# A change to a kernel

A Trainium2 kernel in raw Bass. Each change is traced through the code before it is run; then its result is given, and at the end why.

## The kernel

This version passes the check below. Parts that the changes do not touch are left out, as marked.

~~~python
from contextlib import ExitStack
import numpy as np
import concourse.bass as bass
from concourse import mybir
F32 = mybir.dt.float32
BF16 = mybir.dt.bfloat16
ALU = mybir.AluOpType
ACT = mybir.ActivationFunctionType
AX = mybir.AxisListType
P = 128
B, GRID, D = 2, 16, 64
N = GRID * GRID
HALF = N // P
NG = HALF * B
H8 = 8
NE = 8
# ... lines 17 to 33 left out
class Columns:
    def __init__(self, blocks):
        self.at, self.size = {}, 0
        for name, n in blocks:
            self.at[name] = (self.size, n)
            self.size += n
    def of(self, tensor, name, rows=P):
        a, n = self.at[name]
        return tensor[0:rows, a:a + n]
CONST = Columns([("ident", P), ("heads", P), ("pairs", P), ("rope", 4 * N),
                 ("fold", D), ("experts", 4 * P), ("before", NE * NE), ("pick", 32)])
W0 = Columns([("lk", P), ("lv", P), ("rk", P), ("rv", P), ("out", P), ("w1", P), ("w2", D), ("b1", 1)])
W1 = Columns([("q", P), ("qs", P), ("k", P), ("ks", P), ("v", P), ("o", 2 * D), ("qb", 1), ("qsb", 1)])
W2 = Columns([("q", 512), ("k", 512), ("v", 512), ("u", 4 * D)])
W3 = Columns([("wr", NE), ("w1", NE * HID2), ("w2", 2 * NE * D), ("b1", 2 * NE), ("g", NE), ("b", NE), ("b2", D)])
W5 = Columns([("wr", B * NE), ("w1", NE * P), ("w2", NE * D), ("b1", NE), ("b2", D)])
WM = Columns([("inu", P), ("cw", 2 * P), ("inz", P), ("xp", 112), ("dtw", P), ("out", D),
# ... lines 51 to 53 left out
def hybrid(nc, x, const, w0, w1, w2, w3, w5, wm, rows, out):
    ctx = ExitStack()
    with ctx:
        def sb(name, shape, dt=F32):
            return ctx.enter_context(nc.sbuf_tensor(name, shape, dt))
        spill = nc.dram_tensor("spill", (B, DS + SG, N), F32, kind="Internal").ap()
        sems = {}
        def sem(name):
            if name not in sems:
                sems[name] = ctx.enter_context(nc.semaphore(name))
            return sems[name]
        cst = sb("cst", [P, CONST.size])
        w0t, w1t, w2t = sb("w0t", [P, W0.size]), sb("w1t", [P, W1.size]), sb("w2t", [P, W2.size])
        w3t, w5t = sb("w3t", [P, W3.size]), sb("w5t", [P, W5.size])
        wmt = [sb(f"wmt{k}", [P, WM.size]) for k in range(2)]
        rowt = sb("rowt", [P, ROWS.size])
        X = sb("X", [P, HALF, B, D])
        Y = sb("Y", [P, HALF, B, D])
        Z = sb("Z", [P, HALF, B, D])
        T2a = sb("T2a", [P, N])
        T2b = sb("T2b", [P, N])
        big = sb("big", [P, 6 * 4096])
        stats = sb("stats", [P, 9, NG, 6])
        mv = sb("mv", [P, 9, NG, 2])
        lnv = sb("lnv", [P, 9, NG])
        rstd = sb("rstd", [P, 9, NG])
        small = sb("small", [P, 512])
        b1e_t = sb("b1e", [P, 2 * NE])
        b1e = b1e_t[:]
        pick_b = sb("pick_b", [P, 32], BF16)
        PS = ctx.enter_context(nc.psum_tensor("PS", [P, 8, 512], F32))
        ident = CONST.of(cst, "ident")
        rope = CONST.of(cst, "rope").rearrange("p (t n) -> p t n", t=4)
        lane_mask = sb("lane_mask", [P, 4])
        edge_heads = (0, 5, 1, 4, 2, 7, 3, 6)
        def row(name):
            n = ROWS.at[name][1]
            return ROWS.of(rowt, name).unsqueeze(1).to_broadcast([P, NG, n])
        def groups(tm):
            return tm[:].rearrange("p a b c -> p (a b) c")
        Xg, Yg, Zg = groups(X), groups(Y), groups(Z)
        def half_tm(tm, a):
# ... lines 96 to 107 stand in the diff
        rowmax = big[:, 2048:2080].rearrange("p (i a) -> p i a", a=2)
        rowsum = big[:, 2080:2112].rearrange("p (i a) -> p i a", a=2)
        rowinv = big[:, 2112:2144].rearrange("p (i a) -> p i a", a=2)
        roped = big[:, 2304:2816].rearrange("p (t n) -> p t n", t=2)
        ropet = big[:, 2816:3840].rearrange("p (t u n) -> p t u n", t=2, u=2)
        qm = big[:, 16384:17408].rearrange("p (k n) -> p k n", k=4)
        vpad = big[:, 6144:7168].rearrange("p (a b h e) -> p a b h e", a=2, b=B, h=H8)
        opad = big[:, 7168:8192].rearrange("p (g n) -> p g n", g=4)
        qs = big[:, 20480:22528].rearrange("p (c b n) -> p c b n", c=4, b=B)
        kT = big[:, 10240:12288].rearrange("p (c b n) -> p c b n", c=4, b=B)
        v2 = big[:, 12288:14336].rearrange("p (a b e) -> p a b e", a=2, b=B)
        oT = big[:, 14336:16384].rearrange("p (c b n) -> p c b n", c=4, b=B)
        hid = big[:, 0:8192].rearrange("p (e b n) -> p e b n", e=16, b=B)
        w1g = big[:, 8192:10240]
        yT = big[:, 10496:12544].rearrange("p (e n) -> p e n", e=4)
        wT = big[0:NE, 12544:13056]
        rt = lambda n, size: big[:, 13312 + n:13312 + n + size]
        hid5 = big[:, 0:4096].rearrange("p (e b n) -> p e b n", e=NE, b=B)
        w2w = big[:, 4096:5120].rearrange("p (b e c) -> p b e c", b=B, e=NE)
        y_bank = (2, 6, 0, 2)
        y_ones, y_b2w = big[0:NE, 5120:5248], small[0:NE, 384:512]
        two = lambda name, shape, dt=F32: [sb(f"{name}{n}", shape, dt) for n in range(2)]
        halves = lambda at, n, inner: [big[:, at + n * t:at + n * (t + 1)].rearrange("p (s n) -> p s n", n=inner)
                                       for t in range(2)]
        bsp = halves(0, (DS - SG) * N, N)
        dbu = big[:, 8192:12288].rearrange("p (g s n) -> p g s n", g=NSG, s=SG)
        hst = halves(12288, SG * N, N) + halves(22528, SG * N, N)
        csp = halves(20480, SG * N, N)
        hc = big[:, 16384:20480].rearrange("p (g s n) -> p g s n", g=NSG, s=SG)
# ... lines 137 to 143 left out
        rest = sb("rest", [64, N])
# ... lines 145 to 148 left out
        half_t, power_t = sb("half_t", [P, 1]), sb("power_t", [P, 1])
        sqs = sb("sqs", [P, HALF, D])
        eps_t, eps2_t, zero_t, quad_t = sb("eps_t", [P, 1]), sb("eps2_t", [P, 1]), sb("zero_t", [P, 1]), sb("quad_t", [P, 8])
# ... lines 152 to 157 left out
        def pair_of(bank, c):
            at = bank + 2 * (c // 2)
            return PS[:, at:at + 2, (c % 2) * N:(c % 2 + 1) * N]
        def layer_loaded(eng, i, s):
            eng.wait_ge(sem(f"ld_wm{(s // 2) % 2}"), i * 16 + 16 * (s // 4 + 1))
        block = ctx.enter_context(nc.Block())
        @block.sync
        def _(sp):
            xin = x.rearrange("b (a r) c d -> (r c) a b d", a=HALF)
            for a in range(HALF):
# ... lines 168 to 174 stand in the diff
            sp.dma_start(w2t[:], w2).then_inc(sem("ld_w2"), 16)
            sp.dma_start(w3t[:], w3).then_inc(sem("ld_w3"), 16)
            for k in range(2):
                sp.dma_start(wmt[k][:], wm[k]).then_inc(sem(f"ld_wm{k}"), 16)
            sp.dma_start(w5t[:], w5).then_inc(sem("ld_w5"), 16)
            for u in range(UNITS):
                n, b = u // 2 + 1, u % 2
                if b == 1 and 2 <= n < NL:
                    sp.wait_ge(sem("m_hid"), 2 * n - 2)
                    sp.dma_start(wmt[n % 2][:], wm[n]).then_inc(sem(f"ld_wm{n % 2}"), 16)
                sp.wait_ge(sem("m_xds"), u + 1)
                sp.dma_start(spill[b], xds[b][SG:DS + 2 * SG, :]).then_inc(sem("st_B"), 16)
                sp.wait_ge(sem("st_B"), 16 * (u + 1))
                for g in range(1, NSG):
                    rows_of = spill[b, SG * (g - 1):SG * g].rearrange("s n -> (s n)")
                    sp.dma_start(bsp[b][:, SG * (g - 1):SG * g].rearrange("p s n -> p (s n)"),
                                 rows_of.partition_broadcast(P)).then_inc(sem(f"ld_B{b}{g}"), 16)
                rows_of = spill[b, DS:DS + SG].rearrange("s n -> (s n)")
                sp.dma_start(csp[b][:].rearrange("p s n -> p (s n)"),
                             rows_of.partition_broadcast(P)).then_inc(sem(f"ld_C{b}"), 16)
            oview = out.rearrange("b (a r) c d -> (r c) a b d", a=HALF)
            for a in range(HALF):
                sp.wait_ge(sem("result"), a + 1)
                sp.dma_start(oview[:, a], Z[:, a]).then_inc(sem("stored"), 16)
            sp.wait_ge(sem("stored"), 16 * HALF)
        @block.tensor
        def _(pe):
            def to_T2(src, dst, ready, count, done):
                pe.wait_ge(sem(ready), count)
                for a in range(HALF):
                    last = pe.transpose(dst[:, a * P:(a + 1) * P], half_tm(src, a), ident)
                last.then_inc(sem(done), 1)
            def by_batch(dst, weights, src):
                for b in range(B):
                    r = slice(64 * b, 64 * b + 64)
                    last = pe.matmul(dst(b), weights(r), src[r], start=True, stop=True)
                return last
            pe.wait_ge(sem("ld_x"), 16 * HALF)
# ... lines 213 to 247 stand in the diff
            pe.wait_ge(sem("f0_relu"), 1)
            for a in range(HALF):
                for b in range(B):
                    g = a * B + b
                    last = pe.matmul(PS[:, 4, g * D:(g + 1) * D], mlp_hid[:, b, a * P:(a + 1) * P],
                                     W0.of(w0t, "w2"), start=True, stop=True)
            last.then_inc(sem("f0_y"), 1)
            to_T2(X, PS[:, 3, 0:N], "ln_out", 2, "turned")
            pe.wait_ge(sem("g_stats"), 1)
            pe.matmul(PS[:, 6, 0:2], CONST.of(cst, "pairs"), mv[:, 8, 0, 0:2], start=True, stop=True).then_inc(
# ... lines 258 to 260 left out
            for t, name in enumerate(("q", "qs", "k", "ks")):
                last = pe.matmul(PS[:, t // 2, (t % 2) * N:(t % 2 + 1) * N], W1.of(w1t, name), T2a[:],
# ... lines 263 to 265 left out
            for a in range(HALF):
                last = pe.matmul(PS[:, 2, a * P:(a + 1) * P], T2a[:, a * P:(a + 1) * P], W1.of(w1t, "v"),
                                 start=True, stop=True)
            last.then_inc(sem("r_v"), 1)
            def attention(base, score_ops, value_ops):
                n = B * H8 // 2
                for p in range(-1, n + 1):
# ... lines 273 to 276 left out
                    for t in range(2):
                        i = 2 * p + t
                        if 0 <= p < n:
# ... lines 280 to 282 left out
                            for a in range(2):
                                for m in range(2):
                                    last = pe.transpose(PS[:, 6 + t, m * N + a * P:m * N + (a + 1) * P],
                                                        probs[:, t, a, m * P:(m + 1) * P], ident)
# ... lines 287 to 290 left out
            def r_scores(p):
# ... lines 292 to 298 left out
                for a in range(2):
                    for t, h in enumerate(pair):
                        r = slice(64 * b + 32 * (h // 4), 64 * b + 32 * (h // 4) + 32)
# ... lines 302 to 305 left out
            def r_values(p):
                b = p // 4
                for m in range(2):
                    for t, h in enumerate(edge_heads[2 * (p % 4):2 * (p % 4) + 2]):
# ... lines 310 to 326 left out
            for t, name in enumerate(("q", "k")):
# ... lines 328 to 333 left out
            for a in range(HALF):
                for b in range(B):
                    r = slice(64 * b, 64 * b + 64)
# ... lines 337 to 520 left out
            pe.matmul(PS[:, 1, 0:B * NE], small[:, 16:17].to_broadcast([P, P]), W5.of(w5t, "wr"),
                      start=True, stop=True).then_inc(sem("y_logit"), 1)
            pe.wait_ge(sem("turned_sb"), 6)
            for e in range(NE):
# ... lines 525 to 528 left out
                last = by_batch(lambda b: pair_of(y_bank[e // 2], e % 2)[:, b],
                                lambda r: W5.of(w5t, "w1")[r, e * P:(e + 1) * P], T2a)
# ... lines 531 to 541 left out
            for a in range(HALF):
                last = pe.matmul(PS[:, 5, a * P:(a + 1) * P], T2b[:, a * P:(a + 1) * P], ident,
# ... lines 544 to 547 left out
        def _(v):
# ... lines 549 to 557 left out
            def ln_scale(n, j, src, dst):
                v.wait_ge(sem("ln_rstd"), n)
                v.tensor_tensor(dst, src, rstd[:, j].unsqueeze(2).to_broadcast([P, NG, D]), ALU.mult)\
                    .then_inc(sem("ln_norm"), 1)
            def ln(n, j, src, dst, gain=None, shift=None):
                ln_mean(j, src)
                mean = mv[:, j, :, 0:1].to_broadcast([P, NG, D])
                if gain is None:
                    chain(v.tensor_tensor(dst, src, mean, ALU.subtract))
                else:
                    chain(v.tensor_tensor(dst, src, mean, ALU.subtract))
# ... lines 569 to 572 left out
                    v.wait_ge(sem("ln_norm"), n)
                    v.tensor_tensor(dst, dst, row(shift), ALU.add).then_inc(sem("ln_out"), 1)
            steps = [0]
            def chain(ins):
                steps[0] += 1
                ins.then_inc(sem("v_chain"), 1)
# ... lines 579 to 618 stand in the diff
            v.wait_ge(sem("ln_out"), 1)
# ... lines 620 to 625 stand in the diff
            v.wait_ge(sem("turned"), 3)
            xT = PS[:, 3, 0:N]
            chain(v.bn_stats(stats[:, 8, 0], xT))
            chain(v.bn_aggr(mv[:, 8, 0], stats[:, 8, 0]))
            v.scalar_tensor_tensor(mv[:, 8, 0, 1:2], mv[:, 8, 0, 0:1], mv[:, 8, 0, 0:1], mv[:, 8, 0, 1:2],
                                   ALU.mult, ALU.add).then_inc(sem("g_stats"), 1)
            v.wait_ge(sem("g_pair"), 1)
            chain(v.tensor_copy(small[:, 2:4], PS[:, 6, 0:2]))
            v.scalar_tensor_tensor(small[:, 5:6], small[:, 2:3], small[:, 2:3], small[:, 3:4],
                                   ALU.mult, ALU.subtract).then_inc(sem("g_var"), 1)
            v.wait_ge(sem("g_rstd"), 1)
            v.tensor_scalar(T2a[:], xT, small[:, 2:3], small[:, 7:8], ALU.subtract, ALU.mult)\
# ... lines 638 to 655 left out
            for a in range(HALF):
                v.tensor_tensor(vpad[:, a, :, :, 0:8],
                                PS[:, 2, a * P:(a + 1) * P].rearrange("p (b h e) -> p b h e", b=B, h=H8),
                                vb.unsqueeze(1).to_broadcast([P, B, H8, 8]), ALU.add).then_inc(sem("r_vs"), 1)
            def attention(base, after_pair):
                n = B * H8
                for i in range(n + 1):
                    if i < n:
                        v.wait_ge(sem("h_score"), base + i + 1)
                        v.tensor_reduce(rowmax[:, i], PS[:, i % 4].rearrange("p (a m) -> p a m", a=2), AX.X,
                                        ALU.max, negate=True).then_inc(sem("h_max"), 1)
                    if i >= 1:
                        j = i - 1
                        v.wait_ge(sem("h_exp"), 2 * base + 2 * j + 2)
                        v.reciprocal(rowinv[:, j], rowsum[:, j]).then_inc(sem("h_inv"), 1)
# ... lines 671 to 703 left out
            chain(v.tensor_tensor(Zg, Xg, mv[:, 3, :, 0:1].to_broadcast([P, NG, D]), ALU.subtract))
# ... lines 705 to 708 left out
            v.tensor_copy(T2a[:], PS[:, 2, 0:N]).then_inc(sem("turned_sb"), 1)
# ... lines 710 to 712 left out
            def over(ap, n=NG):
                return ap.unsqueeze(2).to_broadcast([P, n, NE])
            def softmax_shift(dst, src, top, n):
                chain(v.tensor_reduce(top, per(src, n), AX.X, ALU.max))
                chain(v.tensor_tensor(per(dst, n), per(src, n), over(top, n), ALU.subtract))
            def top2(mask, p, n, gt, eq):
                sh = [P, n, NE, NE]
                mine = per(p, n).unsqueeze(3).to_broadcast(sh)
# ... lines 721 to 839 left out
            normf = ROWS.of(rowt, "normf").unsqueeze(1).to_broadcast([P, HALF, D])
            power = small[:, 0:4].rearrange("p (a b) -> p a b", b=B)
            def final_square(b):
                chain(v.tensor_tensor(Z[:, :, b], Y[:, :, b], Y[:, :, b], ALU.mult))
                v.tensor_reduce(power[:, :, b], Z[:, :, b], AX.X, ALU.add).then_inc(sem("n_sum"), 1)
# ... lines 845 to 855 left out
            chain(v.tensor_tensor(Zg, hs2[0][:].rearrange("p a (b e) -> p (a b) e", b=B),
                                  small[:, 8:12].unsqueeze(2).to_broadcast([P, NG, D]), ALU.mult))
# ... lines 858 to 860 left out
            chain(v.tensor_reduce(small[:, 15:16], PS[:, 0, 0:N], AX.X, ALU.add))
            v.tensor_scalar(small[:, 16:17], small[:, 15:16], 1.0 / N, None, ALU.mult).then_inc(sem("y_mean"), 1)
            v.tensor_copy(T2a[:], PS[:, 0, 0:N]).then_inc(sem("turned_sb"), 1)
            lg, pr, wts, msk = (small[:, 32 + 16 * t:48 + 16 * t] for t in range(4))
            sc2, gt2, eq2 = small[:, 96:98], small[:, 128:256], small[:, 256:384]
            load, br = small[:, 100:108], ROWS.of(rowt, "br3")
            v.wait_ge(sem("y_logit"), 1)
            chain(v.tensor_tensor(per(lg, B), per(PS[:, 1, 0:B * NE], B),
                                  br.unsqueeze(1).to_broadcast([P, B, NE]), ALU.add))
# ... lines 870 to 872 left out
            chain(v.tensor_reduce(sc2, per(pr, B), AX.X, ALU.add))
            chain(v.reciprocal(sc2, sc2))
            chain(v.tensor_tensor(per(pr, B), per(pr, B), over(sc2, B), ALU.mult))
            chain(v.tensor_tensor(load, pr[:, 0:NE], pr[:, NE:2 * NE], ALU.add))
            chain(v.reciprocal(load, load))
            chain(v.tensor_scalar(load, load, CAPACITY / N, 1.0, ALU.mult, ALU.min))
            chain(v.tensor_tensor(per(lg, B), per(pr, B), load.unsqueeze(1).to_broadcast([P, B, NE]), ALU.mult))
# ... lines 880 to 882 left out
            chain(v.tensor_reduce(sc2, per(pr, B), AX.X, ALU.add))
            chain(v.reciprocal(sc2, sc2))
# ... lines 885 to 890 left out
            chain(v.tensor_reduce(sc2, per(wts, B), AX.X, ALU.add))
            chain(v.reciprocal(sc2, sc2))
            chain(v.tensor_tensor(per(wts, B), per(wts, B), over(sc2, B), ALU.mult))
            w2y = W5.of(w5t, "w2").rearrange("p (e c) -> p e c", e=NE)
            for b in range(B):
                v.tensor_tensor(w2w[:, b], w2y, wts[:, b * NE:(b + 1) * NE].unsqueeze(2).to_broadcast([P, NE, D]),
                                ALU.mult).then_inc(sem("y_w2w"), 1)
            chain(v.tensor_tensor(per(lg[0:NE], B), per(wts[0:NE], B),
                                  ident[0:NE, 0:NE].unsqueeze(1).to_broadcast([NE, B, NE]), ALU.mult))
            chain(v.tensor_reduce(sc2[0:NE], per(lg[0:NE], B), AX.X, ALU.add))
            chain(v.tensor_tensor(y_b2w.rearrange("p (b c) -> p b c", b=B),
                                  W5.of(w5t, "b2", NE).unsqueeze(1).to_broadcast([NE, B, D]),
                                  sc2[0:NE].unsqueeze(2).to_broadcast([NE, B, D]), ALU.mult))
# ... lines 904 to 907 left out
            v.wait_ge(sem("y_out"), 1)
            chain(v.tensor_tensor(Yg, Yg, PS[:, 5, 0:NG * D].rearrange("p (g c) -> p g c", g=NG), ALU.add))
            ln(8, 7, Yg, Zg, "gamma")
            v.wait_ge(sem("ln_norm"), 8)
            for a in range(HALF):
# ... lines 913 to 918 stand in the diff
                act.wait_ge(sem("ln_aggr"), aggr * NG)
                if twice is None:
                    act.activation(lnv[:, j], mv[:, j, :, 1], ACT.Ln, bias=eps_t[:]).then_inc(sem("ln_log"), 1)
                else:
                    act.activation(lnv[:, j], mv[:, twice, :, 1], ACT.Ln, scale=1.0 + EPS, bias=eps2_t[:])\
                        .then_inc(sem("ln_log"), 1)
                act.wait_ge(sem("ln_log"), n)
# ... lines 926 to 938 stand in the diff
                .then_inc(sem("f0_relu"), 1)
            root(2, 1, 2)
            act.wait_ge(sem("g_var"), 1)
            act.activation(small[:, 6:7], small[:, 5:6], ACT.Ln, scale=-1.0, bias=eps_t[:]).then_inc(sem("g_log"), 1)
            act.wait_ge(sem("g_log"), 1)
            act.activation(small[:, 7:8], small[:, 6:7], ACT.Exp, scale=-0.5).then_inc(sem("g_rstd"), 1)
            def attention(base):
                n = B * H8
                for i in range(n + 1):
                    if i < n:
# ... lines 949 to 951 left out
                        for a in range(2):
                            act.activation(probs[:, i % 2, a], PS[:, i % 4, a * N:(a + 1) * N], ACT.Exp,
                                           bias=rowmax[:, i, a:a + 1], accum_out=rowsum[:, i, a:a + 1])\
                                .then_inc(sem("h_exp"), 1)
                    if i >= 1:
# ... lines 957 to 959 left out
                        copy(probsT[:, (i - 1) % 4].rearrange("p a n -> p (a n)"), PS[:, 6 + (i - 1) % 2])\
# ... lines 961 to 963 left out
            copy(opad[:, 2:4].rearrange("p g n -> p (g n)"), PS[:, 5]).then_inc(sem("r_oT"), 1)
            root(3, 2, 3)
            act.wait_ge(sem("ld_wm0"), 16)
            act.activation(alog[0][:], WM.of(wmt[0], "alog"), ACT.Exp).then_inc(sem("m_alog"), 1)
            for c in range(4):
                act.wait_ge(sem("a_proj"), c // 2 + 1)
                copy(qs[:, c], pair_of(0, c), scale=D ** -0.5).then_inc(sem("a_q"), 1)
# ... lines 971 to 974 left out
            act.activation(rt(32, 32), rt(0, 32), ACT.Exp).then_inc(sem("x_exp"), 1)
            act.wait_ge(sem("x_b1s"), 1)
            for e in range(2 * NE):
                act.wait_ge(sem("x_h"), e // 2 + 1)
                act.activation(hid[:, e], pair_of(4, e % 4), ACT.Gelu,
                               bias=b1e[:, e:e + 1]).then_inc(sem("x_gelu"), 1)
            for pair in range(4):
# ... lines 982 to 984 left out
                copy(big[:, 14336 + 512 * (pair % 2):14336 + 512 * (pair % 2 + 1)], PS[:, 5 + pair % 2])\
# ... lines 986 to 989 left out
            def prep_norm(u, k, b, ready=None):
# ... lines 991 to 994 left out
                for a in range(HALF):
                    act.activation(sqs[:, a], Y[:, a, b], ACT.Square, scale=D ** -0.5,
                                   accum_out=ssq[b][:, a:a + 1]).then_inc(sem("m_ssq"), 1)
            def prep_ht(u, k, b):
                act.wait_ge(sem("m_tr"), u + 1)
                for c in range(2):
                    rows_ = slice(64 * c, 64 * c + 64)
                    act.activation(ht[b][rows_, 3 + c:3 + c + N], tr[rows_], ACT.Copy,
                                   scale=WM.of(wmt[k], "norm")[rows_]).then_inc(sem("m_ht"), 1)
            def prep_sig(u, k, b):
                act.wait_ge(sem("m_zp"), u + 1)
                for s, src in enumerate((ups, zps)):
                    act.activation(sg[b][:, s], src, ACT.Tanh, scale=0.5, bias=hbias[k][:] if s == 0 else 0.0)\
# ... lines 1008 to 1011 left out
                    act.activation(sg[b][:, s], sg[b][:, s], ACT.Copy, scale=0.5, bias=0.5).then_inc(sem("m_sig"), 1)
# ... lines 1013 to 1017 left out
            def prep_softplus(u, k, b):
# ... lines 1019 to 1023 left out
                act.activation(sp_u, sp_u, ACT.Exp, scale=-1.0).then_inc(sem("m_u"), 1)
                act.wait_ge(sem("m_u"), u + 1)
                for q, (kq, bq, _) in enumerate(quadratics()):
                    act.activation(sp_q[b][:, q], sp_u, ACT.Square, scale=kq, bias=quad_t[:, q:q + 1])\
# ... lines 1028 to 1031 left out
            def decay(u, k, b, g, behind=True):
                if behind:
                    act.wait_ge(sem("m_h"), u * NSG + g + -1)
                for n in range(SG):
                    col = SG * g + n
                    one = act.activation(da[g % 2][:, n, 1:N], dt[b][:, 1:N], ACT.Exp, scale=amat[k][:, col:col + 1])
                one.then_inc(sem("m_da"), 1)
            def prep_weights(k):
                act.activation(alog[k][:], WM.of(wmt[k], "alog"), ACT.Exp).then_inc(sem("m_alog"), 1)
# ... lines 1041 to 1078 left out
            act.activation(small[:, 4:8], small[:, 0:4], ACT.Ln, scale=1.0 / D, bias=eps_t[:])\
                .then_inc(sem("n_log"), 1)
            act.wait_ge(sem("n_log"), 1)
            act.activation(small[:, 8:12], small[:, 4:8], ACT.Exp, scale=-0.5).then_inc(sem("n_rstd"), 1)
            root(7, 6, 6)
            slg, spr, swt = small[:, 32:48], small[:, 48:64], small[:, 64:80]
            for n, dst in enumerate((spr, spr, swt)):
                act.wait_ge(sem("y_shift"), n + 1)
                act.activation(dst, slg, ACT.Exp).then_inc(sem("y_exp"), 1)
            for e in range(NE):
                act.wait_ge(sem("y_h"), e // 2 + 1)
                act.activation(hid5[:, e], pair_of(y_bank[e // 2], e % 2), ACT.Gelu,
                               bias=W5.of(w5t, "b1")[:, e:e + 1]).then_inc(sem("y_gelu"), 1)
# ... lines 1092 to 1094 left out
        def _(pool):
            for q, (_, bq, cq) in enumerate(quadratics()):
                pool.memset(quad_t[:, q:q + 1], bq).then_inc(sem("consts0"), 1)
                pool.memset(quad_t[:, 4 + q:5 + q], cq).then_inc(sem("consts0"), 1)
            pool.memset(zero_t[:], 0.0).then_inc(sem("consts0"), 1)
            pool.memset(half_t[:], 0.5).then_inc(sem("consts0"), 1)
            pool.memset(power_t[:], -0.5).then_inc(sem("consts0"), 1)
            pool.memset(eps2_t[:], EPS * EPS).then_inc(sem("consts"), 1)
# ... lines 1103 to 1132 stand in the diff
            for e in range(NE):
                pool.tensor_scalar(w1g[:, e * HID2:(e + 1) * HID2], W3.of(w3t, "w1")[:, e * HID2:(e + 1) * HID2],
                                   W3.of(w3t, "g")[:, e:e + 1], None, ALU.mult).then_inc(sem("x_w1g"), 1)
            def prep_weights(i, s, k):
                layer_loaded(pool, i, s)
                pool.tensor_tensor(hbias[k][:], WM.of(wmt[k], "cb"), half_t[:], ALU.mult).then_inc(sem("consts0"), 1)
                pool.tensor_tensor(wcv[k][:].rearrange("p (t n) -> p t n", t=2),
                                   WM.of(wmt[k], "inu").unsqueeze(1).to_broadcast([P, 2, P]),
                                   WM.of(wmt[k], "cw").rearrange("p (t n) -> p t n", t=2), ALU.mult)\
                    .then_inc(sem("m_wc"), 1)
            def prep_rates(i, s, k):
                pool.wait_ge(sem("m_alog"), i * 2 + s // 2 + 1)
                pool.tensor_tensor(amat[k][:], zero_t[:].to_broadcast([P, DS]), alog[k][:], ALU.subtract)\
                    .then_inc(sem("m_a"), 1)
                pool.tensor_tensor(dmat[k][:], ident, WM.of(wmt[k], "d").to_broadcast([P, P]), ALU.mult)\
                    .then_inc(sem("consts0"), 1)
            def prep_scale(u, b):
                pool.wait_ge(sem("m_ssq"), u * 2)
                pool.tensor_tensor(msq[b][:], ssq[b][:], eps_t[:].to_broadcast([P, 2]), ALU.add)\
                    .then_inc(sem("m_msq"), 1)
                pool.wait_ge(sem("m_msq"), u)
                pool.tensor_tensor(rms[b][:], msq[b][:], power_t[:].to_broadcast([P, 2]), ALU.pow)\
# ... lines 1155 to 1157 left out
                pool.tensor_tensor(hs2[b][:].rearrange("p a (c e) -> p a c e", c=2),
                                   Y[:, :, b].unsqueeze(2).to_broadcast(sh),
                                   rms[b][:].unsqueeze(2).unsqueeze(3).to_broadcast(sh), ALU.mult)\
# ... lines 1161 to 1165 left out
            def prep_rest(u, b):
                pool.wait_ge(sem("m_hi"), u + 1)
                pool.wait_ge(sem("m_xds"), u + 1)
                pool.tensor_tensor(rest[:], xds[b][0:64], stack[b][0:64], ALU.subtract).then_inc(sem("m_rest"), 1)
            def prep_low(u, b):
                pool.wait_ge(sem("m_mid"), u + 1)
                pool.wait_ge(sem("m_quartic"), u * 3 + 3)
                pool.tensor_tensor(stack[b][32:64], rest[32:64], stack[b][32:64], ALU.subtract)\
                    .then_inc(sem("m_stack"), 1)
            def prep_quartic(u, b):
                for q in range(2):
# ... lines 1177 to 1179 left out
                    pool.tensor_tensor(sp_q[b][:, q], sp_q[b][:, q], quad_t[:, 4 + q:5 + q].to_broadcast([P, N]),
# ... lines 1181 to 1183 left out
            def drive(i, s, g, first=False):
# ... lines 1185 to 1191 left out
                pool.tensor_tensor(dbu[:, g], dtu[b][:].unsqueeze(1).to_broadcast([P, SG, N]),
# ... lines 1193 to 1220 left out
            pool.tensor_tensor(rstd[:, 8], lnv[:, 8], power_t[:].to_broadcast([P, NG]), ALU.pow).then_inc(sem("u0_rate"), 1)
# ... lines 1222 to 1231 left out
def constants():
# ... lines 1233 to 1241 left out
    scale = 8.0 ** -0.5
# ... lines 1243 to 1262 left out
def laid_out(i):
    col = lambda a: np.asarray(a).reshape(-1, 1)
    w0 = packed(W0, {**{n: diagonal(i["L0_conv_W_" + n]) for n in ("lk", "lv", "rk", "rv", "out")},
# ... lines 1266 to 1273 left out
    w1 = packed(W1, {"q": diagonal(wq), "qs": diagonal(wq[:, swap]), "k": diagonal(wk), "ks": diagonal(wk[:, swap]),
# ... lines 1275 to 1316 left out
~~~

## The check

Each version is built for the chip and then run in the instruction-level simulator with its race detector on. The run must end, and the outputs must be finite and agree with the reference within bounds. A version can fail by a data race, a semaphore race, a deadlock, NaN or inf, wrong values, a read of memory that it has not written, or a refusal by the build. The simulator fills memory that was never written with NaN and refuses most reads of bytes that still belong to an earlier tile.

## Change 1, to the kernel above

~~~diff
--- before.py
+++ after.py
@@ -96,12 +96,17 @@
             return tm[:, a].rearrange("p b c -> p (b c)")
         proj = big[:, 0:1024].rearrange("p (t n) -> p t n", t=4)
         chunk = lambda n: big[:, 4096 * n:4096 * (n + 1)]
-        lkrk, lvrv, shifted, expd = chunk(1), chunk(2), chunk(3), chunk(4)
+        lkrk, lvrv, ev = chunk(1), chunk(2), chunk(3)
+        shifted, expd = big[:, 16384:16896], big[:, 16896:17408]
+        edge_rate, ratet, lane_rate = big[:, 1024:1056], big[:, 2048:2304], big[:, 1056:1184]
+        group_mask = sb("group_mask", [P, 4])
+        sel, spread = sb("sel", [P, 2, P]), sb("spread", [P, 2, P])
+        strips = (0, 2, 4, 6, 1, 3, 5, 7)
+        strip_bank = (4, 5, 6, 7, 0, 1, 2, 4)
+        SUMMED = 5
         strip = lambda t, c: t[:, 512 * c:512 * (c + 1)].rearrange("p (a q) -> p a q", a=GRID)
-        half_of = lambda t, h: t[:, 2048 * h:2048 * (h + 1)]
-        edge_max = small[:, 0:256]
+        edge_max, edge_sum = small[:, 0:32], small[:, 32:64]
         edge_num = small[:, 256:512]
-        edge_den = big[:, 1024:1280]
         mlp_hid = big[:, 1280:1792].rearrange("p (b n) -> p b n", b=B)
         probs = big[:, 0:1024].rearrange("p (s a m) -> p s a m", s=2, a=2)
         probsT = big[:, 3840:5888].rearrange("p (s a n) -> p s a n", s=4, a=2)
@@ -168,7 +173,6 @@
                 sp.dma_start(X[:, a], xin[:, a]).then_inc(sem("ld_x"), 16)
             nid = CONST.at["rope"][0]
             sp.dma_start(cst[:, 0:nid], const[:, 0:nid]).then_inc(sem("ld_ident"), 16)
-            sp.dma_start(w0t[:], w0).then_inc(sem("ld_w0"), 16)
             sp.dma_start(rowt[:], rows.partition_broadcast(P)).then_inc(sem("ld_rows"), 16)
             sp.dma_start(cst[:, nid:], const[:, nid:]).then_inc(sem("ld_const"), 16)
             sp.dma_start(w1t[:], w1).then_inc(sem("ld_w1"), 16)
@@ -213,35 +217,49 @@
             to_T2(X, PS[:, 0, 0:N], "ld_ident", 16, "turned")
             pe.wait_ge(sem("ld_w0"), 16)
             pe.wait_ge(sem("turned_sb"), 1)
-            for t, name in enumerate(("lk", "rk", "lv", "rv")):
-                last = pe.matmul(PS[:, 1 + t // 2, (t % 2) * N:(t % 2 + 1) * N], W0.of(w0t, name), T2a[:],
-                                 start=True, stop=True)
-                if t % 2:
+            for name, at in (("rk", PS[:, 3, 0:N]), ("lk", PS[:, 1, 0:N]), ("lv", PS[:, 2, 0:N]), ("rv", PS[:, 2, N:2 * N])):
+                last = pe.matmul(at, W0.of(w0t, name), T2a[:], start=True, stop=True)
+                if name != "lv":
                     last.then_inc(sem("e_proj"), 1)
-            for c in range(8):
-                pe.wait_ge(sem("e_lkrk"), c + 1)
-                if c == 0:
-                    pe.wait_ge(sem("e_projs"), 2)
-                pe.matmul(PS[:, c], CONST.of(cst, "heads"), lkrk[:, 512 * c:512 * (c + 1)], start=True, stop=True)\
-                    .then_inc(sem("e_score"), 1)
-            for h in range(2):
-                pe.wait_ge(sem("e_exp"), 4 * h + 4)
-                exps = half_of(expd, h).rearrange("p (c a q) -> p a c q", c=4, a=GRID)
-                for a in range(GRID):
-                    last = pe.matmul(PS[:, h, 0:P].rearrange("p (c q) -> p c q", c=4), ident, exps[:, a],
-                                     start=(a == 0), stop=(a == GRID - 1))
-                last.then_inc(sem("e_den"), 1)
-            pe.wait_ge(sem("ld_w3"), 16)
-            w1raw = W3.of(w3t, "w1")
-            for e in range(2 * NE):
-                last = pe.matmul(PS[:, 2, e:e + 1], w1raw[0:64, e * P:(e + 1) * P],
-                                 W3.of(w3t, "b")[0:64, e // 2:e // 2 + 1], start=True, stop=True)
-            last.then_inc(sem("x_b1"), 1)
-            pe.wait_ge(sem("e_o"), 1)
+            pe.wait_ge(sem("tables"), 6)
+            for n in range(2):
+                last = pe.transpose(PS[:, 4, n * P:(n + 1) * P], sel[:, n], ident)
+            last.then_inc(sem("e_selT"), 1)
+            for i, c in enumerate(strips):
+                k, n = c // 2, c % 2
+                pe.wait_ge(sem("e_lkrk"), i + 1)
+                last = pe.matmul(PS[32 * k:32 * k + 32, 3], sel[:, n, 0:32], lkrk[:, 512 * i:512 * (i + 1)],
+                                 start=(n == 0), stop=(n == 1))
+            last.then_inc(sem("e_score"), 1)
+            pe.wait_ge(sem("e_spread"), 1)
+            pe.wait_ge(sem("e_projs"), 2)
+            pe.wait_ge(sem("e_exp"), 1)
+            for i, c in enumerate(strips):
+                r = slice(32 * (c // 2), 32 * (c // 2) + 32)
+                if i == 7:
+                    pe.wait_ge(sem("e_ev"), 1)
+                pe.matmul(PS[:, strip_bank[i]], spread[r, c % 2], expd[r], start=True, stop=True).then_inc(sem("e_wide"), 1)
+            pe.wait_ge(sem("e_rate"), 2)
+            for n in range(2):
+                last = pe.matmul(PS[:, 3, n * P:(n + 1) * P], spread[:, n], lane_rate, start=True, stop=True)
+            last.then_inc(sem("e_rates"), 1)
+            pe.wait_ge(sem("e_ev"), SUMMED)
+            products = ev.rearrange("p (c a q) -> p c a q", c=8, a=GRID)
+            for a in range(GRID):
+                last = pe.matmul(PS[:, 5, 0:32 * SUMMED].rearrange("p (c q) -> p c q", c=SUMMED), ident,
+                                 products[:, 0:SUMMED, a], start=(a == 0), stop=(a == GRID - 1))
+            last.then_inc(sem("e_sum"), 1)
+            pe.wait_ge(sem("e_o"), 3)
             for a in range(HALF):
                 last = pe.matmul(PS[:, 1, a * P:(a + 1) * P], edge_num[:, a * P:(a + 1) * P], W0.of(w0t, "out"),
                                  start=True, stop=True)
             last.then_inc(sem("e_out"), 1)
+            pe.wait_ge(sem("ld_w3"), 16)
+            w1raw = W3.of(w3t, "w1")
+            for e in range(2 * NE):
+                last = pe.matmul(PS[:, 7, e:e + 1], w1raw[0:64, e * P:(e + 1) * P],
+                                 W3.of(w3t, "b")[0:64, e // 2:e // 2 + 1], start=True, stop=True)
+            last.then_inc(sem("x_b1"), 1)
             to_T2(Y, PS[:, 2, 0:N], "ln_out", 1, "turned")
             pe.wait_ge(sem("turned_sb"), 2)
             by_batch(lambda b: PS[:, 5 + b, 0:N], lambda r: W0.of(w0t, "w1")[r], T2b).then_inc(sem("f0_h"), 1)
@@ -579,40 +597,48 @@
                 v.wait_ge(sem("v_chain"), steps[0])
             v.wait_ge(sem("turned"), 1)
             v.tensor_copy(T2a[:], PS[:, 0, 0:N]).then_inc(sem("turned_sb"), 1)
+            v.wait_ge(sem("ld_ident"), 16)
+            chain(v.tensor_reduce(group_mask[:], ident.rearrange("p (k q) -> p k q", k=4), AX.X, ALU.add))
+            v.wait_ge(sem("e_proj"), 2)
             v.wait_ge(sem("e_projs"), 1)
-            for c in range(8):
-                l = proj[:, 0].rearrange("p (x a) -> p a x", a=GRID)[:, :, 2 * c:2 * c + 2]
+            for i, c in enumerate(strips):
+                l = PS[:, 1, 0:N].rearrange("p (x a) -> p a x", a=GRID)[:, :, 2 * c:2 * c + 2]
                 r = proj[:, 1].rearrange("p (a y) -> p a y", a=GRID)
-                v.tensor_tensor(strip(lkrk, c).rearrange("p a (x y) -> p a x y", y=GRID),
+                v.tensor_tensor(strip(lkrk, i).rearrange("p a (x y) -> p a x y", y=GRID),
                                 l.unsqueeze(3).to_broadcast([P, GRID, 2, GRID]),
                                 r.unsqueeze(2).to_broadcast([P, GRID, 2, GRID]), ALU.mult).then_inc(sem("e_lkrk"), 1)
-            for c in range(9):
-                if c < 8:
-                    v.wait_ge(sem("e_score"), c + 1)
-                    v.tensor_reduce(edge_max[:, 32 * c:32 * c + 32],
-                                    PS[:, c].rearrange("p (a q) -> p q a", a=GRID), AX.X, ALU.max)\
-                        .then_inc(sem("e_max"), 1)
-                if c > 0:
-                    d = c - 1
-                    v.wait_ge(sem("e_max"), c)
-                    m = edge_max[:, 32 * d:32 * d + 32].unsqueeze(1).to_broadcast([P, GRID, 32])
-                    v.tensor_tensor(strip(shifted, d), PS[:, d].rearrange("p (a q) -> p a q", a=GRID), m,
-                                    ALU.subtract).then_inc(sem("e_shift"), 1)
-            v.wait_ge(sem("e_exp"), 4)
-            v.wait_ge(sem("e_lvrv"), 4)
-            chain(v.tensor_tensor(half_of(shifted, 0), half_of(expd, 0), half_of(lvrv, 0), ALU.mult))
-            for h in range(2):
-                if h:
-                    v.wait_ge(sem("e_ev"), 1)
-                v.tensor_reduce(edge_num[:, h * P:(h + 1) * P].rearrange("p (c q) -> p c q", c=4),
-                                half_of(shifted, h).rearrange("p (c a q) -> p c q a", c=4, a=GRID),
-                                AX.X, ALU.add).then_inc(sem("e_num"), 1)
-                v.wait_ge(sem("e_den"), h + 1)
-                v.reciprocal(edge_den[:, h * P:(h + 1) * P], PS[:, h, 0:P]).then_inc(sem("e_num"), 1)
-            v.wait_ge(sem("e_num"), 4)
-            v.tensor_tensor(edge_num, edge_num, edge_den, ALU.mult).then_inc(sem("e_o"), 1)
-            v.wait_ge(sem("x_b1"), 1)
-            v.tensor_tensor(b1e, W3.of(w3t, "b1"), PS[:, 2, 0:16], ALU.add).then_inc(sem("x_b1s"), 1)
+            v.wait_ge(sem("e_score"), 1)
+            chain(v.tensor_reduce(edge_max, PS[:, 3].rearrange("p (a q) -> p q a", a=GRID), AX.X, ALU.max))
+            v.tensor_tensor(shifted.rearrange("p (a q) -> p a q", a=GRID), PS[:, 3].rearrange("p (a q) -> p a q", a=GRID),
+                            edge_max.unsqueeze(1).to_broadcast([P, GRID, 32]), ALU.subtract).then_inc(sem("e_shift"), 1)
+            v.wait_ge(sem("e_exp"), 1)
+            for i in range(8):
+                v.wait_ge(sem("e_wide"), i + 1)
+                v.wait_ge(sem("e_lvrv"), i + 1)
+                v.tensor_tensor(ev[:, 512 * i:512 * (i + 1)], lvrv[:, 512 * i:512 * (i + 1)], PS[:, strip_bank[i]],
+                                ALU.mult).then_inc(sem("e_ev"), 1)
+                if i == 3:
+                    chain(v.tensor_reduce(edge_sum, expd.rearrange("p (a q) -> p q a", a=GRID), AX.X, ALU.add))
+                    v.reciprocal(edge_rate, edge_sum).then_inc(sem("e_rate"), 1)
+                    v.wait_ge(sem("e_rate"), 1)
+                    v.tensor_tensor(lane_rate.rearrange("p (k q) -> p k q", k=4),
+                                    edge_rate.unsqueeze(1).to_broadcast([P, 4, 32]),
+                                    group_mask[:].unsqueeze(2).to_broadcast([P, 4, 32]), ALU.mult).then_inc(sem("e_rate"), 1)
+            number = edge_num.rearrange("p (k n q) -> p n k q", k=4, n=2)
+            rates = ratet.rearrange("p (n k q) -> p n k q", n=2, k=4)
+            for i in range(SUMMED, 8):
+                v.wait_ge(sem("e_ev"), i + 1)
+                v.tensor_reduce(number[:, 1, i - 4], strip(ev, i).rearrange("p a q -> p q a"), AX.X, ALU.add)\
+                    .then_inc(sem("e_num"), 1)
+            v.wait_ge(sem("e_num"), 8 - SUMMED)
+            v.wait_ge(sem("e_rates"), 2)
+            v.tensor_tensor(number[:, 1, SUMMED - 4:4], number[:, 1, SUMMED - 4:4], rates[:, 1, SUMMED - 4:4], ALU.mult)\
+                .then_inc(sem("e_o"), 1)
+            sums = PS[:, 5, 0:32 * SUMMED].rearrange("p (k q) -> p k q", q=32)
+            v.wait_ge(sem("e_sum"), 1)
+            v.tensor_tensor(number[:, 0], sums[:, 0:4], rates[:, 0], ALU.mult).then_inc(sem("e_o"), 1)
+            v.tensor_tensor(number[:, 1, 0:SUMMED - 4], sums[:, 4:SUMMED], rates[:, 1, 0:SUMMED - 4], ALU.mult)\
+                .then_inc(sem("e_o"), 1)
             v.wait_ge(sem("e_out"), 1)
             chain(v.tensor_tensor(Yg, Xg, PS[:, 1, 0:NG * D].rearrange("p (g c) -> p g c", g=NG), ALU.add))
             ln(1, 0, Yg, Yg, "agg_g", "agg_b")
@@ -620,6 +646,8 @@
             v.wait_ge(sem("turned"), 2)
             v.tensor_copy(T2b[:], PS[:, 2, 0:N]).then_inc(sem("turned_sb"), 1)
             chain(v.tensor_tensor(Yg, Yg, row("b2"), ALU.add))
+            v.wait_ge(sem("x_b1"), 1)
+            v.tensor_tensor(b1e, W3.of(w3t, "b1"), PS[:, 7, 0:16], ALU.add).then_inc(sem("x_b1s"), 1)
             v.wait_ge(sem("f0_y"), 1)
             chain(v.tensor_tensor(Xg, Yg, PS[:, 4, 0:NG * D].rearrange("p (g c) -> p g c", g=NG), ALU.add))
             ln(2, 1, Xg, Xg, "ln2_g", "ln2_b")
@@ -913,6 +941,7 @@
                 v.tensor_tensor(half_tm(Z, a), half_tm(Z, a), half_tm(X, a), ALU.add).then_inc(sem("result"), 1)
         @block.scalar
         def _(act):
+            act.dma_start(w0t[:], w0).then_inc(sem("ld_w0"), 16)
             act.preload_act_table_set("natural_log_exp_and_others")
             copy = lambda dst, src, **kw: act.activation(dst, src, ACT.Copy, **kw)
             def root(n, j, aggr, twice=None):
@@ -926,13 +955,15 @@
                 act.activation(rstd[:, j], lnv[:, j], ACT.Exp, scale=-0.5).then_inc(sem("ln_rstd"), 1)
             act.wait_ge(sem("consts"), 2)
             act.wait_ge(sem("e_proj"), 1)
-            copy(proj[:, 0:2].rearrange("p t n -> p (t n)"), PS[:, 1]).then_inc(sem("e_projs"), 1)
-            act.wait_ge(sem("e_proj"), 2)
+            copy(proj[:, 1], PS[:, 3, 0:N]).then_inc(sem("e_projs"), 1)
+            act.wait_ge(sem("e_proj"), 3)
             copy(proj[:, 2:4].rearrange("p t n -> p (t n)"), PS[:, 2]).then_inc(sem("e_projs"), 1)
-            for c in range(8):
-                act.wait_ge(sem("e_shift"), c + 1)
-                act.activation(strip(expd, c), strip(shifted, c), ACT.Exp, scale=8.0 ** -0.5)\
-                    .then_inc(sem("e_exp"), 1)
+            act.wait_ge(sem("e_selT"), 1)
+            copy(spread[:].rearrange("p n m -> p (n m)"), PS[:, 4, 0:2 * P]).then_inc(sem("e_spread"), 1)
+            act.wait_ge(sem("e_shift"), 1)
+            act.activation(expd, shifted, ACT.Exp, scale=8.0 ** -0.5).then_inc(sem("e_exp"), 1)
+            act.wait_ge(sem("e_rates"), 1)
+            copy(ratet, PS[:, 3, 0:N]).then_inc(sem("e_rates"), 1)
             root(1, 0, 1)
             act.wait_ge(sem("f0_h"), 1)
             act.activation(mlp_hid, PS[:, 5:7, 0:N], ACT.Relu, bias=W0.of(w0t, "b1"))\
@@ -1103,30 +1134,32 @@
             pool.memset(eps_t[:], EPS).then_inc(sem("consts"), 1)
             pool.wait_ge(sem("ld_ident"), 16)
             lanes = CONST.of(cst, "heads").rearrange("p (g k e) -> p g k e", g=4, k=4)[:, :, :, 0]
-            pool.tensor_tensor(lane_mask[:], lanes[:, 0], lanes[:, 1], ALU.add).then_inc(sem("lanes"), 1)
+            pool.tensor_tensor(lane_mask[:], lanes[:, 0], lanes[:, 1], ALU.add).then_inc(sem("tables"), 1)
             for g in range(2, 4):
-                pool.wait_ge(sem("lanes"), g - 1)
-                pool.tensor_tensor(lane_mask[:], lane_mask[:], lanes[:, g], ALU.add).then_inc(sem("lanes"), 1)
+                pool.wait_ge(sem("tables"), g - 1)
+                pool.tensor_tensor(lane_mask[:], lane_mask[:], lanes[:, g], ALU.add).then_inc(sem("tables"), 1)
+            pool.memset(sel[:], 0.0).then_inc(sem("tables"), 1)
+            pool.wait_ge(sem("tables"), 4)
+            heads = CONST.of(cst, "heads").rearrange("p (h e) -> p h e", h=16)[:, :, 0]
+            for n in range(2):
+                pool.tensor_copy(sel[:, n].rearrange("p (k m) -> p k m", k=4)[:, :, 16 * n:16 * n + 16],
+                                 heads.unsqueeze(1).to_broadcast([P, 4, 16])).then_inc(sem("tables"), 1)
             pool.wait_ge(sem("e_projs"), 2)
-            pool.wait_ge(sem("e_lkrk"), 8)
-            for c in range(8):
+            for i, c in enumerate(strips):
                 l = proj[:, 2].rearrange("p (x a) -> p a x", a=GRID)[:, :, 2 * c:2 * c + 2]
                 r = proj[:, 3].rearrange("p (a y) -> p a y", a=GRID)
-                pool.tensor_tensor(strip(lvrv, c).rearrange("p a (x y) -> p a x y", y=GRID),
+                pool.tensor_tensor(strip(lvrv, i).rearrange("p a (x y) -> p a x y", y=GRID),
                                    l.unsqueeze(3).to_broadcast([P, GRID, 2, GRID]),
                                    r.unsqueeze(2).to_broadcast([P, GRID, 2, GRID]), ALU.mult)\
                     .then_inc(sem("e_lvrv"), 1)
-            pool.wait_ge(sem("e_exp"), 8)
-            pool.wait_ge(sem("e_lvrv"), 8)
-            pool.tensor_tensor(half_of(shifted, 1), half_of(expd, 1), half_of(lvrv, 1), ALU.mult).then_inc(sem("e_ev"), 1)
             for b in range(B):
                 pool.memset(ht[b][:], 0.0).then_inc(sem("consts0"), 1)
             pool.wait_ge(sem("ld_const"), 16)
             pool.tensor_copy(pick_b[:], CONST.of(cst, "pick")).then_inc(sem("consts0"), 1)
-            pool.wait_ge(sem("e_o"), 1)
+            pool.wait_ge(sem("e_o"), 3)
             pool.memset(vpad, 0.0).then_inc(sem("r_vs"), 1)
             pool.wait_ge(sem("r_rope"), 1)
-            pool.wait_ge(sem("lanes"), 3)
+            pool.wait_ge(sem("tables"), 3)
             for k in range(4):
                 pool.tensor_scalar(qm[:, k], roped[:, 0], lane_mask[:, k:k + 1], None, ALU.mult).then_inc(sem("r_qm"), 1)
             pool.wait_ge(sem("ld_w3"), 16)
~~~

### Trace

1. Hunks in order.
- Names: `lkrk, lvrv, ev` are `big` chunks 1, 2, 3. `shifted` and `expd` shrink to 512 columns at 16384 and 16896. New are `edge_rate` (1024:1056), `lane_rate` (1056:1184), `ratet` (2048:2304), and tensors `group_mask`, `sel`, `spread`. `edge_max` and `edge_sum` use `small` 0:64.
- Sync: the `w0t` load leaves this queue.
- Tensor: projections go to banks 3, 1, 2; `sel` transposes to bank 4; scores to four partition blocks of bank 3; eight wide matmuls; rates to bank 3; sums to bank 5; `x_b1` moves to bank 7.
- Vector: `group_mask`, products, one softmax, `ev`, rates, `e_o` to 3, and a later `x_b1` read.
- Scalar: the `w0t` load, new copies, one Exp.
- GpSimd: semaphore `tables` replaces `lanes`, `sel` is built, `lvrv` loses its wait on `e_lkrk`.

2. Projections. The loop runs rk, lk, lv, rv, and `if name != "lv"` gives `e_proj` 1, 2, 3. ScalarE waits 1 and copies bank 3 to `proj[:, 1]`. VectorE waits `e_proj` 2 and `e_projs` 1, then reads lk directly from `PS[:, 1, 0:N]`. ScalarE waits 3 before copying all of bank 2. Does rv's `start=True` damage lv in the same bank? The Trainium skill's PSUM page says that flag clears bits and not data, and matmuls complete in order, so lv survives. `proj[:, 0]` is no longer written, and the new product loop no longer reads it.

3. `sel` on GpSimd. Lane sums bring `tables` to 1, 2, 3, each waiting for its predecessor; the memset brings 4; `pool.wait_ge(sem("tables"), 4)` precedes the copies, which bring 5 and 6. Only this engine increments, and 4 needs all four instructions. The later wait for 3 follows that wait for 4, so an early memset cannot falsely satisfy it. The copy shapes are [P, 4, 16] both sides. `heads` lies before `rope`, inside the `ld_ident` load, already waited. PE waits `tables` 6 before transposing, and the whole of `sel` is written by then.

4. Scores. Strips are 0, 2, 4, 6, 1, 3, 5, 7. At i=0, c=0 gives k=0, n=0, start on partitions 0-31. At i=3, c=6 starts 96-127. At i=4, c=1 accumulates into 0-31, and i=7 into 96-127. Do four open groups in one bank clear each other? The PSUM page makes the zero region bank by 32-partition quadrant, and calls groups in different quadrants independent. The 32-wide outputs at 0, 32, 64, 96 are legal column tiles. `sel[:, n, 0:32]` is zero outside columns 16n to 16n+15, so the n=1 add leaves the n=0 lanes alone, and lane 32k+16n+h holds head h of strip 2k+n. Bank 3's earlier rk was copied before `e_projs` 1, which VectorE needed before `e_lkrk` 1.

5. Softmax. The maximum over a is chained before the subtraction; `e_shift` goes to ScalarE; `e_exp` releases PE. All 128 lanes were written, so no NaN fill is read. The scale still applies after subtracting the maximum, and every sum includes exp(0).

6. Wide matmuls. Transposing `sel[:, n]` puts head h at each row 32k+16n+h, so `spread[r, c % 2]` with `expd[r]` selects exactly strip c. Operands both start at 32k. ScalarE's `e_spread` is waited. Banks: i=0 uses 4, whose transpose was copied by `e_spread`; 5, 6, 7 are free; i=4 uses 0, copied to T2a at `turned_sb` 1; i=5 uses 1, released by `e_lkrk` 8; i=6 uses 2, released by `e_projs` 2; i=7 uses 4 again. Does the last overwrite strip 0, or do different row tiles meet in that bank? `if i == 7: pe.wait_ge(sem("e_ev"), 1)` orders it after VectorE's read, hence after matmul 0.

7. The product loop on VectorE. Trip 0 waits `e_wide` 1 and `e_lvrv` 1; trip 3 then sums `expd`, chained, takes the reciprocal to `e_rate` 1, waits, and writes `lane_rate` to reach 2; trip 7 waits 8 and 8. GpSimd needs only `e_projs` 2 and `tables`, and uses the same strip order, so slot i matches. PE's wait at i=7 needs trip 0 only, which needs `e_wide` 1 only. No cycle forms. Each instruction has at most one PSUM input.

8. Rates. `group_mask` is one where lane lies in group k. The matmul over 128 lanes therefore gives at column 128n+32k+q the rate of strip 2k+n, and `rates` unpacks (n k q) the same way. Bank 3 was last read by the subtraction, before `e_exp`. `e_rates` becomes 1 by PE, then 2 by ScalarE after waiting 1; VectorE waits 2. The two increments are ordered.

9. Sums. PE waits `e_ev` 5, which covers slots 0 to 4 and the read of bank 5 at trip 1. The 16 matmuls write [P, 5, 32], starting once. Meanwhile VectorE reads banks 1, 2, 4. Slots 5, 6, 7 are reduced after `e_ev` 6, 7, 8 into `number[:, 1, 1:4]`. `v.wait_ge(sem("e_num"), 8 - SUMMED)` is 3, matching three reduces. Slot 4 is k=0, n=1, and takes `sums[:, 4:5]` with `rates[:, 1, 0:1]`. Columns 64k+32n+q equal 32c+q, so all eight strips are filled once. `e_o` reaches 3, matched by PE and GpSimd.

10. After the output. `e_out` overwrites bank 1 after `e_o` 3, hence after trip 5. Bank 7 for `x_b1` was read at trip 3. Can something write bank 7 before VectorE reads 0:16? The printed PE work next uses banks 2, 5, 6, 4, 3; the read stands before `f0_y`, and attention needs later VectorE work. PE issues `x_b1` before its wait on `ln_out` 1 and needs only `ld_w3`, so no deadlock arises. f0_h in banks 5 and 6 follows `e_o` 3.

11. Memory. `mlp_hid` 1280:1792 misses `lane_rate`; `ratet` ends at 2304 where `roped` begins. `qm` covers `shifted` and `expd`, but is written after `r_rope`, which VectorE or its successors reach after the edge stage; the line incrementing it is left out. `vpad` lies in `lkrk`, and waits `e_o` 3. SBUF grows by 1024 + 1024 + 16 bytes per partition; the total cannot be formed because tensor sizes are left out. Moving `w0t` to ScalarE keeps its 16 increment, and PE waits on it.

12. Removed parts. `half_of`, `edge_den`, `e_max`, `e_den` and `lanes` have no remaining printed user. Unseen lines cannot be checked.

13. Weighing. No printed line yields a fault. The riskiest new access is the interleaved accumulation of four quadrants in bank 3, closed by `start=(n == 0), stop=(n == 1)` with distinct `32 * k` partitions. The second is the reuse of bank 4, closed by the `e_ev` wait. What remains is unseen space and builder treatment. The forecast is a pass.

Verdict before the run: it passes the check (chance of passing: 86 in 100).

### Result

The version passed the check.

## Why change 1 passed

A near version failed with a data race:

~~~text
PsumBankConflict: PSUM bank conflict (core 0): PE WRITE(PS) and the earlier PE WRITE(PS) both use PSUM bank 3, partitions 0-31, and nothing orders them: the earlier instruction is PE instruction #24 and engine PE is only synchronized with PE instructions through #16. PSUM collision: two Tensor Engine matmuls from different row tiles (stationary operands at SBUF partitions 0 and 32, tiling mode 32x128) write the same PSUM bank quadrant (partitions 0-127 and 0-127) without ordering. The PE array runs different row tiles of one tiling mode concurrently; on trn2 this is NRT error 1004 (PSUM_COLLISION) at 4 or more fp32 columns per matmul and silently wrong sums at 1-2 columns.
[cut]
~~~

From that version to this one (the hunks that bear on the fault; one other is left out):

~~~diff
--- before.py
+++ after.py
@@ -99,5 +99,6 @@
         lkrk, lvrv, ev = chunk(1), chunk(2), chunk(3)
         shifted, expd = big[:, 16384:16896], big[:, 16896:17408]
-        edge_rate, ratet = big[:, 1024:1056], big[:, 2048:2304]
+        edge_rate, ratet, lane_rate = big[:, 1024:1056], big[:, 2048:2304], big[:, 1056:1184]
+        group_mask = sb("group_mask", [P, 4])
         sel, spread = sb("sel", [P, 2, P]), sb("spread", [P, 2, P])
         strips = (0, 2, 4, 6, 1, 3, 5, 7)
@@ -237,11 +238,10 @@
                 r = slice(32 * (c // 2), 32 * (c // 2) + 32)
                 if i == 7:
-                    pe.wait_ge(sem("e_rate"), 1)
-                    for j, d in enumerate(strips):
-                        q = slice(32 * (d // 2), 32 * (d // 2) + 32)
-                        last = pe.matmul(PS[:, 3, 32 * j:32 * j + 32], spread[q, d % 2], edge_rate[q], start=True, stop=True)
-                    last.then_inc(sem("e_rates"), 1)
                     pe.wait_ge(sem("e_ev"), 1)
                 pe.matmul(PS[:, strip_bank[i]], spread[r, c % 2], expd[r], start=True, stop=True).then_inc(sem("e_wide"), 1)
+            pe.wait_ge(sem("e_rate"), 2)
+            for n in range(2):
+                last = pe.matmul(PS[:, 3, n * P:(n + 1) * P], spread[:, n], lane_rate, start=True, stop=True)
+            last.then_inc(sem("e_rates"), 1)
             pe.wait_ge(sem("e_ev"), SUMMED)
             products = ev.rearrange("p (c a q) -> p c a q", c=8, a=GRID)
@@ -598,4 +598,6 @@
             v.wait_ge(sem("turned"), 1)
             v.tensor_copy(T2a[:], PS[:, 0, 0:N]).then_inc(sem("turned_sb"), 1)
+            v.wait_ge(sem("ld_ident"), 16)
+            chain(v.tensor_reduce(group_mask[:], ident.rearrange("p (k q) -> p k q", k=4), AX.X, ALU.add))
             v.wait_ge(sem("e_proj"), 2)
             v.wait_ge(sem("e_projs"), 1)
@@ -618,4 +618,11 @@
                 v.tensor_tensor(ev[:, 512 * i:512 * (i + 1)], lvrv[:, 512 * i:512 * (i + 1)], PS[:, strip_bank[i]],
                                 ALU.mult).then_inc(sem("e_ev"), 1)
+                if i == 3:
+                    chain(v.tensor_reduce(edge_sum, expd.rearrange("p (a q) -> p q a", a=GRID), AX.X, ALU.add))
+                    v.reciprocal(edge_rate, edge_sum).then_inc(sem("e_rate"), 1)
+                    v.wait_ge(sem("e_rate"), 1)
+                    v.tensor_tensor(lane_rate.rearrange("p (k q) -> p k q", k=4),
+                                    edge_rate.unsqueeze(1).to_broadcast([P, 4, 32]),
+                                    group_mask[:].unsqueeze(2).to_broadcast([P, 4, 32]), ALU.mult).then_inc(sem("e_rate"), 1)
             number = edge_num.rearrange("p (k n q) -> p n k q", k=4, n=2)
             rates = ratet.rearrange("p (n k q) -> p n k q", n=2, k=4)
~~~

The place that could most easily have broken is the rates in bank 3. This version writes them with `pe.matmul(PS[:, 3, n * P:(n + 1) * P], spread[:, n], lane_rate, start=True, stop=True)`: both matmuls take all 128 partitions as contraction, so no two row tiles meet in the bank. `group_mask[:]` zeroes the lanes of other groups in `lane_rate`, so each column block still carries only its own strip's rate.

The near version ran eight matmuls of `spread[q, d % 2]` with `edge_rate[q]`, each on a 32-partition slice and all into bank 3, with nothing between them. The message names bank 3 and stationary operands at partitions 0 and 32, tiling mode 32x128. Strips 0 and 2, the first two trips, fit that; which trip is instruction #24 is likely, not stated. Disjoint columns do not help.

The rule is in the Trainium skill's PSUM page and in the message: different row tiles must not access one PSUM bank at the same time, and software has to order them.

The wide matmuls do use different row tiles, but `strip_bank` repeats only bank 4, and `pe.wait_ge(sem("e_ev"), 1)` puts VectorE's read between those two writes.

On a chip. No chip run of this version is shown, and a pass in the simulator leaves that open.

The trace in hindsight. The forecast was right. Step 6 decided most: it asked whether "different row tiles meet in that bank" and closed bank 4 with the `e_ev` wait. Step 8 noted a matmul "over 128 lanes" for the rates but never put the row-tile question to bank 3, where the near version failed.

Step 7 is false in "GpSimd needs only `e_projs` 2 and `tables`": it also waits `ld_ident` 16, a DMA count. It is false again in saying that trip 0 "needs `e_wide` 1 only": `v.wait_ge(sem("e_lvrv"), i + 1)` makes that trip wait for GpSimd too, as the step's own first sentence says. Step 10 is false in "needs only `ld_w3`": `pe.wait_ge(sem("e_o"), 3)` stands earlier on that queue. None of these forms a cycle.

Step 11's `r_rope` order rested on a left-out line, and its space total was left open. The pass settles both for the build and simulator only.

To carry over. When small matmuls of one tiling mode take 32-partition slices of the stationary operand, check that those from different slices write different PSUM banks or quadrants, or have a completed wait or an explicit drain between them; disjoint columns of one bank quadrant do not suffice.
